# A change to a kernel

A Trainium2 kernel in Tile. Each change is traced through the code before it is run; then its result is given, and at the end why.

## The inputs

From the reference program:

~~~python
kernel_name = 'mk_conv_attn_hybrid_d2_conv_nchw256_9d83c4'
~~~

The reference program's inputs, by name, type and shape:

~~~text
x: float32 [4, 256, 32, 32]
L0_conv_norm_w: float32 [256]
L0_conv_norm_b: float32 [256]
L0_conv_skip_scale: float32 [1]
L0_conv_m_inw: float32 [4, 256, 64]
L0_conv_m_convw: float32 [4, 128, 4]
L0_conv_m_convb: float32 [4, 128]
L0_conv_m_xpw: float32 [4, 36, 128]
L0_conv_m_dtw: float32 [4, 128, 4]
L0_conv_m_dtb: float32 [4, 128]
L0_conv_m_alog: float32 [4, 128, 16]
L0_conv_m_d: float32 [4, 128]
L0_conv_m_outw: float32 [4, 64, 128]
L0_conv_qdw_w: float32 [4, 64, 3]
L0_conv_qdw_b: float32 [4]
L0_conv_qpw_w: float32 [4, 4, 1]
L0_conv_qpw_b: float32 [4]
L0_conv_rdw_w: float32 [256, 1, 3]
L0_conv_rdw_b: float32 [256]
L0_conv_rpw_w: float32 [256, 256, 1]
L0_conv_rpw_b: float32 [256]
L0_conv_fdw_w: float32 [512, 1, 3]
L0_conv_fdw_b: float32 [512]
L0_conv_fpw_w: float32 [256, 512, 1]
L0_conv_fpw_b: float32 [256]
L0_conv_lc_w: float32 [256, 1, 3]
L0_conv_lc_b: float32 [256]
L0_conv_attn_inw: float32 [768, 256]
L0_conv_attn_inb: float32 [768]
L0_conv_attn_outw: float32 [256, 256]
L0_conv_attn_outb: float32 [256]
L0_conv_lgn_w: float32 [256]
L0_conv_lgn_b: float32 [256]
L0_conv_fc_w: float32 [256, 512]
L0_conv_fc_b: float32 [256]
L0_conv_dwc_w: float32 [256, 1, 3, 3]
L0_conv_dwc_b: float32 [256]
L0_conv_proj_w: float32 [256, 256]
L0_conv_proj_b: float32 [256]
L1_attn_Wq: float32 [256, 256]
L1_attn_bq: float32 [256]
L1_attn_Wk: float32 [256, 256]
L1_attn_bk: float32 [256]
L1_attn_Wv: float32 [256, 256]
L1_attn_bv: float32 [256]
L1_ffn_gate_w: float32 [256, 16]
L1_ffn_gate_b: float32 [16]
L1_ffn_w1: float32 [16, 256, 512]
L1_ffn_w2: float32 [16, 256, 512]
L1_ffn_w3: float32 [16, 512, 256]
~~~

## The kernel

This version passes the check below. Parts that the changes do not touch are left out, as marked.

~~~python
import contextlib
import numpy as np
import concourse.bacc as bacc
import concourse.bass as bass
import concourse.tile as tile
from concourse import mybir
from concourse.bass_utils import run_bass_kernel_spmd
F32 = mybir.dt.float32
BF16 = mybir.dt.bfloat16
AF = mybir.ActivationFunctionType
ALU = mybir.AluOpType
AX = mybir.AxisListType
PSUM = bass.MemoryType.PSUM
B, C, HH, WW = 4, 256, 32, 32
N = HH * WW
NP = N + 2
P = 128
CT = C // P
NT = N // P
NB, DM, DIN, DS, DTR, K = 4, 64, 128, 16, 4, 4
NH, HD = 8, 32
NE, HID = 16, 512
DB, XL = P // DS, K - 1
# ... lines 24 to 31 left out
QSCALE = 1.0 / HD**0.5
# ... lines 33 to 129 left out
class Plan:
# ... lines 131 to 133 left out
        self.main, self.fill, self.low = {}, {}, {}
        self.writer, self.readers = {}, {}
        self.banks, self.position, self.count, self.spare = [], -1, 0, (1, 2)
# ... lines 137 to 140 left out
        bank = Bank()
# ... lines 142 to 145 left out
    def beside(self, first, middle, last, low=False):
# ... lines 147 to 157 left out
    def add(self, engine, ns, emit, reads=(), writes=(), bank=None, take=False, give=False, pos=None, lag=0, crit=False, tiled=False):
        reads, writes = list(reads), list(writes)
        banks = bank if isinstance(bank, list) else [] if bank is None else [bank]
        for bank in banks:
            (reads if give or engine != "PE" else writes).extend(bank.keys)
        deps = []
        for k in reads:
            if k in self.writer:
                deps.append(self.writer[k])
        for k in writes:
            deps.extend(self.readers.get(k, ()))
            if k in self.writer:
                deps.append(self.writer[k])
        op = dict(
            engine=engine, ns=ns, emit=emit, deps=deps, banks=banks, take=take, give=give, pos=pos, lag=lag,
            end=None, at=None, n=self.count, other=None, second=None, glued=False, crit=crit, tiled=tiled,
        )
        self.count += 1
        for bank in banks:
            bank.ops.append(op)
        for k in reads:
            self.readers.setdefault(k, []).append(op)
        for k in writes:
            self.writer[k], self.readers[k] = op, []
        if self.group is None:
            self.stage = op["at"] = self.stage if pos is None else pos
            self.main.setdefault(engine, []).append(op)
        else:
            self.group.append(op)
            self.side.setdefault(engine, []).append(op)
        return op
    def choose(self, e, now, best, start):
# ... lines 190 to 193 left out
        late = self.position - f[1]["at"]
# ... lines 195 to 199 left out
    def run(self):
        time = dict.fromkeys(self.LATENCY, 0.0)
# ... lines 202 to 247 left out
        while left:
            choices = []
            for e in time:
                pick = self.choose(e, time[e], best, start)
                pick, kind = pick if pick is not None else (None, None)
                low = best(e, self.low.get(e, ()), "low", 40, lambda op: op["at"] <= self.position)
# ... lines 254 to 296 left out
            for bank in op["banks"] if op["give"] else ():
# ... lines 298 to 303 left out
        self.time = time
class Steady(Plan):
    TURN = 93
    LATENCY = {"PE": 210, "DVE": 120, "ACT": 145, "POOL": 110, "SP": 100}
    OVER = {"PE": 400, "DVE": 400, "ACT": 350, "POOL": 0, "SP": 0}
# ... lines 309 to 324 left out
def body(tc, g, out):
    nc = tc.nc
    act, mm = nc.scalar.activation, nc.tensor.matmul
    ts, tt, stt = nc.vector.tensor_scalar, nc.vector.tensor_tensor, nc.vector.scalar_tensor_tensor
    HALVES = (slice(0, 512), slice(512, 1024))
# ... lines 330 to 332 left out
    with pool("const", 1) as cp, pool("dram", 1, space=bass.MemoryType.DRAM) as drp, contextlib.ExitStack() as late:
# ... lines 334 to 338 left out
        ident, grp, avg = cst[:, 0:P], cst[:, P : 2 * P], cst[:, 2 * P : 3 * P]
        c0 = 3 * P
        iota = cst[:, c0 : c0 + NE]
        before, ones = cst[:, c0 + NE : c0 + NE + P], cst[:, c0 + NE + P : c0 + NE + 2 * P]
        c0 += NE + 2 * P
        tok2, itile, ipart = cst[:, c0 : c0 + TT], cst[:, c0 + TT : c0 + TT + NTILE], cst[:, c0 + TT + NTILE : c0 + TT + NTILE + 1]
        strip = cst[:, c0 + TT + NTILE + 1 :]
        vec = load("vec", [P, VCOLS])
        def V(name, j=0, n=1):
            return vec[:, VOFF[name] + j : VOFF[name] + j + n]
# ... lines 349 to 357 left out
        xmp = late.enter_context(pool("xm", 1))
        XM = []
        for b in range(B):
            t = xmp.tile([P, CT, XL + N + 1], F32, tag=f"xm{b}", name=f"xm{b}")
            nc.gpsimd.memset(t[:, :, 0:XL], 0.0)
            nc.gpsimd.memset(t[:, :, XL + N :], 0.0)
            XM.append(t)
        NJ = DIN // DB
        order = [(nb, b) for b in range(B) for nb in range(NB)]
        NBLK = NJ * len(order)
        with pool("mconst", 1) as mc, pool("front", 1) as fp, pool("dts", 2, space=bass.MemoryType.DRAM) as dsp, pool(
            "mps", 1, space=PSUM
        ) as mps:
            m_cu = mc.tile([P, CT, K, DIN], F32, tag="m_cu", name="m_cu")
# ... lines 372 to 377 stand in the diff
                q0 = (nb % 2) * DM
                return slice(q0, q0 + DM), XM[b][q0 : q0 + DM, nb // 2]
            def big():
                return mps.tile([P, N], F32, tag="mm", name="mm")
            def front(n):
                nb, b = order[n]
                rows_in, xb = block(nb, b)
                r = state[n] = {}
                def project(part):
                    if part == 0:
                        r["pu"] = big()
                    h = HALVES[part // 2]
                    for k in range(part % 2 * 2, part % 2 * 2 + 2):
                        mm(r["pu"][:, h], m_cu[rows_in, nb // 2, k], xb[:, k + h.start : k + h.stop], start=k == 0, stop=k == K - 1)
                def silu():
                    r["u"] = fp.tile([P, N], F32, tag="u", name="u", bufs=3)
                    act(r["u"], r["pu"], AF.Silu, bias=V("convb", nb), scale=1.0)
                def project_dt():
                    r["pdt"] = big()
                    for h in HALVES:
                        mm(r["pdt"][:, h], m_wdt[:, nb, :], r["u"][:, h], start=True, stop=True)
                def exps():
                    e = r["e"] = fp.tile([P, N], F32, tag="e", name="e")
                    dt = r["dt"] = fp.tile([P, N], F32, tag="dt", name="dt")
                    act(e, r["pdt"], AF.Abs, bias=V("dtb", nb), scale=1.0)
                    act(dt, r["pdt"], AF.Relu, bias=V("dtb", nb), scale=1.0)
                    act(e, e, AF.Exp, scale=-1.0)
                    act(r["pdt"], e, AF.Identity, bias=one, scale=1.0)
                def rest():
                    stt(r["e"], r["pdt"], -1.0, r["e"], ALU.add, ALU.subtract)
                    nc.gpsimd.tensor_tensor(r["dt"], r["dt"], r["e"], ALU.subtract)
# ... lines 409 to 415 left out
                def part1():
                    p = r["parts"] = fp.tile([P, 3, N], BF16, tag="parts", name="parts")
                    nc.scalar.copy(p[:, 0], r["e"])
                    nc.gpsimd.tensor_tensor(r["e"], r["e"], p[:, 0], ALU.subtract)
                def part2():
                    p = r["parts"]
                    nc.scalar.copy(p[:, 1], r["e"])
                    nc.gpsimd.tensor_tensor(p[:, 2], r["e"], p[:, 1], ALU.subtract)
# ... lines 424 to 431 left out
                def spread(c):
                    p = big()
# ... lines 434 to 436 left out
                    nc.scalar.copy(t, p)
                return [(i - 5, lambda i=i: project(i)) for i in range(4)] + [
# ... lines 439 to 441 left out
            def gate(n):
                nb, b = order[n]
                rows_in, xb = block(nb, b)
                p = big()
                for h in HALVES:
                    mm(p[:, h], m_in[rows_in, nb // 2, DIN:], xb[:, XL + h.start : XL + h.stop], start=True, stop=True)
                state[n]["sz"] = fp.tile([P, N], F32, tag="sz", name="sz")
                act(state[n]["sz"], p, AF.Silu)
            def gated(n):
# ... lines 451 to 453 left out
                else:
                    nc.scalar.copy(u, pY)
            def times_gate(n):
                nc.gpsimd.tensor_tensor(state[n]["u"], state[n]["u"], state[n]["sz"], ALU.mult)
            def project_out(n, i):
                nb, b = order[n]
                if i == 0:
                    state[n]["po"] = big()
                po, h = state[n]["po"], HALVES[i]
                two = m_out[:, nb // 2 * 2 : nb // 2 * 2 + 2].rearrange("p n d -> p (n d)")
                mm(po[:, h], sdiag, XM[b][:, nb // 2, XL + h.start : XL + h.stop], start=True, stop=False)
                mm(po[:, h], two, state[n]["u"][:, h], start=False, stop=True)
            def store(n):
                nb, b = order[n]
                rows_out, xb = block(nb, b)
                nc.scalar.copy(xb[:, XL : XL + N], state[n]["po"][rows_out])
            def module_gate(b, step):
                q12 = late_gate[0]
                if step == 0:
                    if b == 0:
                        nc.gpsimd.memset(q12, 0.0)
                    p = big()
                    for h in HALVES:
                        for k in range(CT):
                            mm(p[:96, h], qdw[:, k, :], XM[b][:, k, XL + h.start : XL + h.stop], start=k == 0, stop=k == CT - 1)
                    for j in range(3):
                        rows_j = slice(32 * j, 32 * j + NB)
                        act(
                            q12[rows_j, 2 - j : 2 - j + N], p[rows_j], AF.Identity,
                            bias=V("qdw_b")[rows_j] if j == 1 else 0.0, scale=1.0,
                        )
                else:
                    k, t = step - 1, late_gate[1]
                    p = big()
                    for h in HALVES:
                        mm(p[:, h], qpw[:, k * P : (k + 1) * P], q12[:, 1 + h.start : 1 + h.stop], start=True, stop=True)
                    act(t, p, AF.Sigmoid, bias=V("qpw_b", k), scale=1.0)
            def module(b, k):
                x = XM[b][:, k, XL : XL + N]
# ... lines 493 to 495 left out
            with pool("scan", 6) as sp, pool("yps", 1, space=PSUM) as yps, pool("dps", 2, space=PSUM) as dps, pool("lnA", 1) as wp:
                pre = Plan()
                first = [dps.tile([P, N], F32, tag="dBu", name="dBu") for i in range(2)]
                third = yps.tile([P, N], F32, tag="y", name="pY")
                pre.banks = [t[:, h] for t in first for h in HALVES] + [third[:, 0:512]]
                pg = third[:, 512 : 512 + 2 * B * CT].rearrange("p (b i k) -> p b i k", b=B, i=2)
                add, pre.spare, pre.slack, pre.split = pre.add, (2, 3), 700, True
                pre.between = lambda: mm(third[:, N - P :], ident, ident, start=True, stop=True)
                xs = [[sp.tile([P, N], F32, tag="hs", name="hs") for k in range(CT)] for b in range(B - 1)]
                for b in range(B - 1, B):
                    t = wp.tile([P, CT, N], F32, tag=f"xs{b}", name=f"xs{b}")
                    xs.append([t[:, k] for k in range(CT)])
# ... lines 508 to 514 stand in the diff
                m_in = load("m_in", [P, CT, 2 * DIN], where=mc)
                nc.sync.dma_start(out=convr, in_=g["convr"])
                m_xp = load("m_xp", [DTR, NB, DIN], where=mc)
                m_dt = load("m_dt", [DTR, NB, DIN], where=mc)
                pickf = fp.tile([P, N], F32, tag="sz", name="sz")[:96, : 32 // DB * P].rearrange("k (j p) -> k j p", p=P)
                nc.sync.dma_start(out=pickf, in_=g["pick"].rearrange("k (j p) -> k j p", j=32 // DB))
                m_bc = load("m_bc", [P, NB, 2 * P], where=mc)
                for b in range(1, B):
                    for k in range(CT):
                        nc.sync.dma_start(out=xs[b][k], in_=g["x"][b, k * P : (k + 1) * P])
                m_out = load("m_out", [P, NB, DM], where=mc)
# ... lines 526 to 536 left out
                smalls = wp.tile([P, B, 3, NT], F32, tag="smalls", name="smalls")
                def XS(b, ks=range(CT), hs=range(2)):
                    return [("xs", b, k, h) for k in ks for h in hs]
                def XN(b, ks=range(CT), hs=range(2)):
                    return [("xn", b, k, h) for k in ks for h in hs]
                def small_root(r, v, tmp):
                    ts(v, v, EPS, None, ALU.add)
                    nc.vector.tensor_copy(r, v.bitcast(mybir.dt.int32))
                    ts(tmp.bitcast(mybir.dt.int32), r, -0.5, float(0x5F3759DF), ALU.mult, ALU.add)
# ... lines 546 to 550 left out
                def normalise(b):
                    x, r = xs[b], roots[b]
                    sq = dst = XM[b][:, :, XL : XL + N]
                    cols = slice(b * CT, (b + 1) * CT)
                    mine = [("gn", b)]
                    for k in range(CT):
                        j = b * CT + k
                        add("DVE", 1170, lambda k=k, j=j: nc.vector.tensor_reduce(sums[:, j : j + 1], x[k], AX.X, ALU.add), XS(b, [k]), [("sum", b, k)])
                    add("PE", 350, lambda: mm(pg[:, b, 0], grp, sums[:, cols], start=True, stop=True), [("sum", b, k) for k in range(CT)], mine)
                    add("DVE", 160, lambda: ts(nmean[:, cols], pg[:, b, 0], -1.0, None, ALU.mult), mine, mine)
                    for k in range(CT):
                        j = b * CT + k
                        add(
                            "ACT", 1350, lambda k=k, j=j: act(sq[:, k], x[k], AF.Square, bias=nmean[:, j : j + 1], scale=1.0, accum_out=ssq[:, j : j + 1]),
                            mine + XS(b, [k]), XN(b, [k]) + [("ssq", b, k)],
                        )
                    add("PE", 350, lambda: mm(pg[:, b, 1], grp, ssq[:, cols], start=True, stop=True), [("ssq", b, k) for k in range(CT)], mine)
                    def scale():
                        nc.vector.tensor_copy(gvar[:, cols], pg[:, b, 1])
                        small_root(grstd[:, cols], gvar[:, cols], gtmp[:, cols])
                    add("DVE", 2100, scale, mine, mine)
                    for k in range(CT):
                        j = b * CT + k
                        add(
                            "DVE", 820, lambda k=k, j=j: ts(x[k], x[k], nmean[:, j : j + 1], grstd[:, j : j + 1], ALU.add, ALU.mult),
                            mine + XS(b, [k]), XS(b, [k]),
                        )
                    for h in range(2):
                        bank = pre.bank()
                        def mean(h=h, bank=bank):
                            for k in range(CT):
                                mm(bank.t, avg, x[k][:, HALVES[h]], start=k == 0, stop=k == CT - 1)
                        add("PE", 1720, mean, XS(b, hs=[h]), (), bank, take=True)
                        for k in range(CT):
                            add(
                                "DVE", 690, lambda k=k, h=h, bank=bank: tt(x[k][:, HALVES[h]], x[k][:, HALVES[h]], bank.t, ALU.subtract),
                                XS(b, [k], [h]), XS(b, [k], [h]), bank, give=k == CT - 1,
                            )
                    for h in range(2):
# ... lines 590 to 623 stand in the diff
                                "DVE", 690, lambda h=h: tt(dst[:, 0, HALVES[h]], x[0][:, HALVES[h]], banks[h].t, ALU.mult),
                                XS(b, [0], [h]) + banks[h].keys, XN(b, [0], [h]),
                            )
                            add(
                                "ACT", 580, lambda h=h: act(dst[:, 0, HALVES[h]], dst[:, 0, HALVES[h]], AF.Identity, bias=V("norm_b", 0), scale=V("norm_w", 0)),
# ... lines 629 to 660 stand in the diff
                            mm(bank.t[:, nb * DIN : (nb + 1) * DIN], m_xp[:, nb], m_dt[:, nb], start=True, stop=True)
                    add("PE", 2000, low_rank, (), (), bank, take=True)
                    add("DVE", 690, lambda: nc.vector.tensor_copy(m_wdt, bank.t.rearrange("p (n d) -> p n d", n=NB)), (), ["m_wdt"], bank, give=True)
                    add("DVE", 420, lambda: nc.vector.tensor_copy(pick, pickf), (), ["pick"])
                    for nb in range(NB):
                        add("DVE", 150, lambda nb=nb: ts(ddiag[:, nb], ident, V("dd", nb), None, ALU.mult))
                    add("DVE", 150, lambda: ts(sdiag, ident, V("skip"), None, ALU.mult))
                    add("ACT", 1540, lambda: act(aneg, V("alog", 0, NB * DS), AF.Exp), (), ["aneg"])
                    add("DVE", 200, lambda: ts(aneg, aneg, -1.0, None, ALU.mult), ["aneg"], ["aneg"])
                def first_front():
                    r = state[0] = {}
                    rows_in, xb = block(0, 0)
                    for name, bufs, tag in (("u", 3, "u"), ("e", 1, "e"), ("dt", 1, "dt"), ("B", 2, "bc0"), ("C", 2, "bc1")):
                        r[name] = fp.tile([P, N], F32, tag=tag, name=tag, bufs=bufs)
                    p = r["parts"] = fp.tile([P, 3, N], BF16, tag="parts", name="parts")
                    U = r["U"] = fp.tile([96, 4, N], BF16, tag="U", name="U", bufs=2)
                    r["ds"] = dsp.tile([NJ, DB, N], F32, tag="ds", name="ds")
                    u, e, dt = r["u"], r["e"], r["dt"]
                    for h, H in enumerate(HALVES):
                        bank = pre.bank()
# ... lines 681 to 688 stand in the diff
                        add("PE", 860, lambda h=h, H=H: mm(pd[h].t, m_wdt[:, 0, :], u[:, H], start=True, stop=True), [("u", h), "m_wdt"], (), pd[h], take=True)
                    for h, H in enumerate(HALVES):
                        add("ACT", 570, lambda h=h, H=H: act(e[:, H], pd[h].t, AF.Abs, bias=V("dtb", 0), scale=1.0), pd[h].keys, [("e", h)])
                        add("ACT", 570, lambda h=h, H=H: act(dt[:, H], pd[h].t, AF.Relu, bias=V("dtb", 0), scale=1.0), pd[h].keys, [("dt", h)])
                    for h, H in enumerate(HALVES):
                        add("ACT", 570 + 1280 * (h == 0), lambda h=h, H=H: act(e[:, H], e[:, H], AF.Exp, scale=-1.0), [("e", h)], [("e", h)])
                        add("DVE", 690, lambda h=h, H=H: ts(pd[h].t, e[:, H], 1.0, None, ALU.add), [("e", h)] + pd[h].keys, pd[h].keys)
                        add("DVE", 690, lambda h=h, H=H: stt(e[:, H], pd[h].t, -1.0, e[:, H], ALU.add, ALU.subtract), pd[h].keys + [("e", h)], [("e", h)])
                        add("POOL", 1180, lambda h=h, H=H: nc.gpsimd.tensor_tensor(dt[:, H], dt[:, H], e[:, H], ALU.subtract), [("e", h), ("dt", h)], [("dt", h)])
                    for h, H in enumerate(HALVES):
                        add("ACT", 580 + 1280 * (h == 0), lambda h=h: act(pd[h].t, pd[h].t, AF.Ln), pd[h].keys, pd[h].keys)
                        add("DVE", 690, lambda h=h, H=H: tt(dt[:, H], dt[:, H], pd[h].t, ALU.add), [("dt", h)] + pd[h].keys, [("dt", h)], pd[h], give=True)
                    add("SP", 900, lambda: nc.sync.dma_start(out=r["ds"].rearrange("j d n -> (j d) n"), in_=dt), [("dt", 0), ("dt", 1)], ["ds"], lag=2000)
                    for h, H in enumerate(HALVES):
                        add("DVE", 640, lambda H=H: tt(e[:, H], dt[:, H], u[:, H], ALU.mult), [("dt", h), ("u", h)], [("e", h)])
                        add("ACT", 570, lambda H=H: nc.scalar.copy(p[:, 0, H], e[:, H]), [("e", h)], [("p", 0, h)])
                        add("DVE", 640, lambda H=H: tt(e[:, H], e[:, H], p[:, 0, H], ALU.subtract), [("e", h), ("p", 0, h)], [("e", h)])
                        add("ACT", 570, lambda H=H: nc.scalar.copy(p[:, 1, H], e[:, H]), [("e", h)], [("p", 1, h)])
                        add("DVE", 640, lambda H=H: tt(p[:, 2, H], e[:, H], p[:, 1, H], ALU.subtract), [("e", h), ("p", 1, h)], [("p", 2, h)])
                    for q in range(3):
                        for t in range(4):
                            engine, queue = ("SP", nc.sync) if t < 2 else ("POOL", nc.gpsimd)
# ... lines 711 to 714 left out
                    for c in range(2):
                        for h, H in enumerate(HALVES):
                            bank = pre.bank()
                            add("PE", 860, lambda c=c, H=H, bank=bank: mm(bank.t, m_bc[:, 0, c * P : (c + 1) * P], u[:, H], start=True, stop=True), [("u", h)], (), bank, take=True)
                            add("ACT", 580, lambda c=c, H=H, bank=bank: nc.scalar.copy(r["BC"[c]][:, H], bank.t), (), [("bc", c, h)], bank, give=True)
# ... lines 720 to 722 left out
                def fetch(t):
                    if t < NBLK:
                        dAs[t] = sp.tile([P, N], F32, tag="dA", name="dA", bufs=5)
                        nc.sync.dma_start(out=dAs[t], in_=state[t // NJ]["ds"][which(t)].unsqueeze(0).to_broadcast([DS, DB, N]))
                def decay(t):
                    if t < NBLK:
                        c = order[t // NJ][0] * NJ + which(t)
                        act(dAs[t], dAs[t], AF.Exp, scale=aneg[:, c : c + 1])
# ... lines 731 to 733 left out
                        dBus[t] = dps.tile([P, N], F32, tag="dBu", name="dBu")
# ... lines 735 to 760 left out
                behind = []
                for b in range(B):
                    add("SP", 0, lambda: None, (), XS(b), lag=(9500, 13000, 16000, 19000)[b])
# ... lines 764 to 768 left out
                    add("SP", 900, lambda t=t: fetch(t), ["ds"], [("dA", t)], lag=3000)
                add("ACT", 2400, lambda: decay(0), [("dA", 0), "aneg"], [("dA", 0)])
                add("PE", 1720, lambda: select(0), [("U", q, t) for q in range(3) for t in range(4)] + ["pick"], [("dBu", 0)])
                for t in range(1, 3):
                    add("ACT", 1150, lambda t=t: decay(t), [("dA", t), "aneg"], [("dA", t)])
                add("PE", 1720, lambda: select(1), [("U", q, t) for q in range(3) for t in range(4)] + ["pick"], [("dBu", 1)])
                with pre.beside(-1, -1, -1, low=True):
                    for b in range(1, B):
                        normalise(b)
# ... lines 778 to 784 stand in the diff
                    for t in range(NBLK + 4):
                        n, j = t // NJ, t % NJ
                        if t < NBLK:
                            r = state[n]
                            dBu = dBus.pop(t)
                            tt(dBu, dBu, r["B"], ALU.mult)
                            hs = hss[t] = sp.tile([P, N], F32, tag="hs", name="hs")
                            nc.vector.tensor_tensor_scan(hs, dAs.pop(t), dBu, 0.0, ALU.mult, ALU.add)
# ... lines 793 to 804 left out
                        for i, step in behind:
# ... lines 806 to 809 left out
                        last = n == len(order)
                        for i in range(2):
                            if n > 0 and j == (3 if last else 8 + i):
                                project_out(n - 1, i)
                        if n > 0 and j == (3 if last else 9):
                            store(n - 1)
                        if not last and j == 10:
# ... lines 817 to 821 left out
        X = [t[:, :, XL : XL + N] for t in XM]
        plan = Steady()
        plan.rather_act, plan.early = 300, 100
        rp = late.enter_context(pool("route", 1))
# ... lines 826 to 829 left out
        with pool("sets", 1) as wp, pool("work", 1) as kp, pool("ps2", 1, space=PSUM) as ps:
            sets, wbufs = [], []
            for s in range(2):
                both = [wp.tile([P, 2 * CT * n], F32, tag=f"b{s}{j}", name=f"b{s}{j}") for j, n in enumerate((N, NP))]
# ... lines 834 to 850 left out
            rss = [kp.tile([P, CT, NT, 4], F32, tag=f"rs{i}", name=f"rs{i}") for i in range(2)]
            swaps = [kp.tile([P, 512], F32, tag=f"qs{i}", name=f"qs{i}") for i in range(2)]
            sts = [kp.tile([P, 4, CT], F32, tag=f"st{i}", name=f"st{i}") for i in range(2)]
            small = kp.tile([P, 16 + B * CT], F32, tag="small", name="small")
            fcb, projb, inbq, qbias, wmean, grb = small[:, 0:2], small[:, 2:4], small[:, 4:6], small[:, 6:8], small[:, 8:12], small[:, 16:]
            S = [ps.tile([P, N], F32, tag=f"s{i}", name=f"s{i}") for i in range(2)]
            plan.banks = [ps.tile([P, 512], F32, tag=f"k{i}", name=f"k{i}") for i in range(4)]
# ... lines 858 to 860 left out
            def BK(b, j, ks=range(CT), hs=range(2)):
                return [(b % 2, j, k, h) for k in ks for h in hs]
            def keys_of(b, j):
                return lambda ks=range(CT), hs=range(2): BK(b, j, ks, hs)
# ... lines 865 to 867 left out
            def taps(b, dst, dkeys, src, skeys, wname, bname, k):
                plan.either(
                    1050, 725, lambda: act(dst, src[:, 1 : 1 + N], AF.Identity, bias=V(bname, k), scale=V(wname, 3 * k + 1)),
                    lambda: ts(dst, src[:, 1 : 1 + N], V(wname, 3 * k + 1), V(bname, k), ALU.mult, ALU.add), skeys, dkeys,
                )
                for o in (0, 2):
                    add(
                        "DVE", 1195, lambda o=o: stt(dst, src[:, o : o + N], V(wname, 3 * k + o), dst, ALU.mult, ALU.add),
                        skeys + dkeys, dkeys,
                    )
            def matmuls(bank, w, m, parts, h, keys):
                for k in range(len(parts)):
                    def emit(k=k):
                        mm(bank.t, w[:, k, m * P : (m + 1) * P], parts[k][:, HALVES[h]], start=k == 0, stop=k == len(parts) - 1)
                    add("PE", 859, emit, keys[k], (), bank, take=k == 0)
            def prepare():
                bank = plan.bank()
                def bias():
# ... lines 886 to 890 left out
                banks = [plan.bank() for _ in range(CT)]
# ... lines 892 to 897 left out
                    add("DVE", 400, lambda i=i: nc.vector.tensor_copy(fcw[:, CT + i, :], banks[i].t[:, 0:C]), (), ["fcw"], banks[i], give=True)
# ... lines 899 to 931 left out
                add("DVE", 150, lambda: nc.vector.tensor_copy(qbias, qb.t[:, 0:2]), (), ["qbias"], qb, give=True)
# ... lines 933 to 939 left out
                    add("DVE", 400, lambda i=i: nc.vector.tensor_copy(wq[:, i], joint[i].t[:, 0:C]), (), ["wq"], joint[i], give=True)
            def ahead_of(b):
                buf, xm = sets[b % 2], XM[b]
# ... lines 943 to 948 left out
                for h in range(2) if b == B - 1 else ():
# ... lines 950 to 954 left out
                    def shifted(h=h, bank=bank):
                        for j in range(3):
                            rows_j, c0 = slice(32 * j, 32 * j + NB), HALVES[h].start + 2 - j
                            act(
                                q12[rows_j, c0 : c0 + 512], bank.t[rows_j], AF.Identity,
                                bias=V("qdw_b")[rows_j] if j == 1 else 0.0, scale=1.0,
# ... lines 961 to 977 left out
                        add("POOL", 2350, lambda k=k: nc.gpsimd.tensor_tensor(X[b][:, k], X[b][:, k], buf[1][:, k], ALU.mult), BK(b, 1, [k]), KX(b, [k]))
# ... lines 979 to 990 left out
                xs, xm2 = mid(b, 3), mid(b, 2)
# ... lines 992 to 1010 left out
                def heads(*ms):
                    for m in ms:
                        for h in range(2):
# ... lines 1014 to 1017 left out
                            def evict(on_act, m=m, h=h, j=j, k=k, bank=bank, crossed=crossed):
                                dst, bias, scale = mid(b, j)[k], inbq[:, m : m + 1] if m < CT else V("inb", m), QSCALE if m < CT else 1.0
# ... lines 1020 to 1054 left out
            def attention(n):
# ... lines 1056 to 1062 left out
                if n < B * per:
                    b, qt, k, two = where(n)
# ... lines 1065 to 1078 left out
                    for i in range(2):
                        u = (2 * n + i) % 8
                        add(
                            "DVE", 1130, lambda i=i, u=u: nc.vector.tensor_reduce(nms[u], S[i], AX.X, ALU.max, negate=True),
# ... lines 1083 to 1085 left out
                        add(
                            "ACT", 1100, lambda i=i, u=u, hd=hd: act(
                                prs[u % 4], S[i], AF.Exp, bias=nms[u], scale=1.0, accum_out=rss[b % 2][:, k, qt, hd : hd + 1]
                            ), [("s", i, 0), ("s", i, 1), ("nm", u)], [("pr", u % 4), ("rs", b % 2)], crit=True,
                        )
                def turn(i):
                    b, qt, k, two = where(n - 1)
                    u, m = (2 * (n - 1) + i) % 4, (n - 1) // 2 % 2
                    for half in range(2):
                        bank = plan.bank()
                        def transpose(half=half, bank=bank):
                            for j in range(4):
                                c0 = half * 512 + j * P
                                nc.tensor.transpose(bank.t[:, j * P : (j + 1) * P], prs[u][:, c0 : c0 + P], ident)
                        add("PE", 440, transpose, [("pr", u)], (), bank, take=True)
                        dst = pTs[m][half][:, 2 * two + i]
                        plan.either(
                            470, 598, lambda dst=dst, bank=bank: nc.scalar.copy(dst, bank.t), lambda dst=dst, bank=bank: nc.vector.tensor_copy(dst, bank.t),
                            (), [("pT", m, half, two, i)], bank, give=True,
                        )
                def weigh():
                    b, qt, k, jh = where(n - 3)
# ... lines 1108 to 1120 left out
                    add("PE", 1011, weighted, [("pT", m, jh, t, i) for t in range(2) for i in range(2)] + BK(b, 0, [jh]), (), bank, take=jh == 0, tiled=True)
                    dst = mid(b, 2)[k][:, qt * P : (qt + 1) * P]
                    if jh == 1:
                        plan.either(
                            145, 195, lambda: nc.scalar.copy(dst, bank.t[:, 0:P]), lambda: nc.vector.tensor_copy(dst, bank.t[:, 0:P]),
                            (), BK(b, 2, [k], [qt // 4]), bank, give=True,
# ... lines 1127 to 1133 left out
            def normalised(parts, keys, sq, sqkeys, r, rkey, groups, last=False):
                for hs in groups:
                    cols = slice(HALVES[hs[0]].start, HALVES[hs[-1]].stop)
                    n = len(hs)
                    for k in range(CT):
                        add("ACT", 75 + 450 * n, lambda k=k, cols=cols: act(sq[k][:, cols], parts[k][:, cols], AF.Square), keys([k], hs), sqkeys([k], hs))
                    banks = {h: plan.bank() for h in hs}
                    if not last:
                        add(
                            "POOL", 1180 * n, lambda cols=cols: nc.gpsimd.tensor_tensor(sq[0][:, cols], sq[0][:, cols], sq[1][:, cols], ALU.add),
                            sqkeys(hs=hs), sqkeys([0], hs),
                        )
                    def var(hs=hs, banks=banks):
                        for h in hs:
                            for k in range(CT if last else 1):
                                mm(banks[h].t, avg, sq[k][:, HALVES[h]], start=k == 0, stop=last <= k)
                    add("PE", (1720 if last else 860) * n, var, sqkeys(hs=hs), (), list(banks.values()), take=True)
                    def first(hs=hs, cols=cols, banks=banks):
                        for h in hs:
                            act(r[:, HALVES[h]], banks[h].t, AF.Ln, bias=eps, scale=1.0)
                        act(r[:, cols], r[:, cols], AF.Exp, scale=-0.5)
                    add("ACT", 1540 + 1000 * n, first, [k for x in banks.values() for k in x.keys], [rkey])
                    tmp = sq[0]
                    add("DVE", 30 + 560 * n, lambda cols=cols: stt(tmp[:, cols], r[:, cols], -0.5, r[:, cols], ALU.mult, ALU.mult), [rkey], sqkeys([0], hs))
                    for h in hs:
                        add(
                            "DVE", 600, lambda h=h, banks=banks: stt(tmp[:, HALVES[h]], banks[h].t, EPS, tmp[:, HALVES[h]], ALU.add, ALU.mult),
                            sqkeys([0], [h]), sqkeys([0], [h]), banks[h], give=True,
                        )
                    add("DVE", 30 + 560 * n, lambda cols=cols: stt(r[:, cols], tmp[:, cols], 1.5, r[:, cols], ALU.add, ALU.mult), [rkey] + sqkeys([0], hs), [rkey])
                    for k in range(CT):
                        add(
                            "DVE" if last else "POOL", (640 if last else 1180) * n,
                            lambda k=k, cols=cols: (nc.vector if last else nc.gpsimd).tensor_tensor(parts[k][:, cols], parts[k][:, cols], r[:, cols], ALU.mult),
                            [rkey] + keys([k], hs), keys([k], hs),
                        )
            def after_of(b):
                buf, rs, st = sets[b % 2], rss[b % 2], sts[b % 2]
                oT, xo, xd = mid(b, 2), mid(b, 0), mid(b, 2)
                add("DVE", 480, lambda: nc.vector.reciprocal(rs, rs), [("rs", b % 2)], [("rs", b % 2)])
                for k in range(CT):
                    rx = buf[1][:, k].rearrange("p (t h d) -> p t h d", t=NT, h=4)
                    add("ACT", 940, lambda k=k, rx=rx: nc.scalar.copy(rx, rs[:, k].unsqueeze(3).to_broadcast([P, NT, 4, HD])), [("rs", b % 2)], BK(b, 1, [k]))
                    for h in range(2):
                        bank = plan.bank()
# ... lines 1179 to 1186 stand in the diff
                        )
                parts = [X[b][:, k] for k in range(CT)] + oT
                for h in range(2):
                    for m in range(CT):
                        bank = plan.bank()
                        keys = [KX(b, [k], [h]) + ["fcw"] for k in range(CT)] + [BK(b, 2, [k], [h]) for k in range(CT)]
                        matmuls(bank, fcw, m, parts, h, keys)
                        plan.either(
                            590, 600, lambda m=m, h=h, bank=bank: act(xo[m][:, HALVES[h]], bank.t, AF.Identity, bias=fcb[:, m : m + 1], scale=1.0),
                            lambda m=m, h=h, bank=bank: ts(xo[m][:, HALVES[h]], bank.t, fcb[:, m : m + 1], None, ALU.add),
                            ["fcb"], BK(b, 0, [m], [h]), bank, give=True,
# ... lines 1198 to 1200 left out
                def gelu():
                    for k in range(CT):
                        act(xo[k], xo[k], AF.Gelu, bias=V("lgn_b", k), scale=V("lgn_w", k), accum_out=st[:, 0, k : k + 1])
                key = [("st", b % 2)]
                add("ACT", 3870, gelu, BK(b, 0), BK(b, 0) + key)
                add("DVE", 100, lambda: ts(st[:, 0], st[:, 0], -1.0 / N, None, ALU.mult), key, key)
                def squares():
                    for k in range(CT):
                        act(buf[1][:, k], xo[k], AF.Square, bias=st[:, 0, k : k + 1], scale=1.0, accum_out=st[:, 1, k : k + 1])
                add("ACT", 2280, squares, BK(b, 0) + key, BK(b, 1) + key)
                add("DVE", 100, lambda: ts(st[:, 1], st[:, 1], 1.0 / N, None, ALU.mult), key, key)
                def root():
                    act(st[:, 2], st[:, 1], AF.Ln, bias=eps, scale=1.0)
                    act(st[:, 2], st[:, 2], AF.Exp, scale=-0.5)
                add("ACT", 1720, root, key, key)
# ... lines 1216 to 1220 left out
                for k in range(CT):
                    add(
                        "DVE", 845, lambda k=k: ts(
                            xi[:, 1 : 1 + HH, 1 : 1 + WW], xo[k].rearrange("p (h w) -> p h w", h=HH),
                            st[:, 0, k : k + 1], st[:, 2, k : k + 1], ALU.add, ALU.mult,
                        ), BK(b, 0, [k]) + key, ["xi"],
                    )
                    for j in range(9):
                        def conv(k=k, j=j):
                            d3 = xd[k].rearrange("p (h w) -> p h w", h=HH)
                            src = xi[:, j // 3 : j // 3 + HH, j % 3 : j % 3 + WW]
                            wj = V("dwc_w", 9 * k + j)
                            if j == 0:
                                ts(d3, src, wj, V("dwc_b", k), ALU.mult, ALU.add)
                            else:
                                stt(d3, src, wj, d3, ALU.mult, ALU.add)
                        add("DVE", 1200, conv, ["xi"] + BK(b, 2, [k]), BK(b, 2, [k]))
                for h in range(2):
                    bank = plan.bank()
                    add(
                        "POOL", 1050, lambda h=h: nc.gpsimd.tensor_tensor(xo[0][:, HALVES[h]], xd[0][:, HALVES[h]], xd[1][:, HALVES[h]], ALU.add),
                        BK(b, 2, hs=[h]), BK(b, 0, [0], [h]),
                    )
                    add("PE", 860, lambda h=h, bank=bank: mm(bank.t, avg, xo[0][:, HALVES[h]], start=True, stop=True), BK(b, 0, [0], [h]), (), bank, take=True)
                    for k in range(CT):
                        add(
                            "DVE", 600, lambda k=k, h=h, bank=bank: tt(xd[k][:, HALVES[h]], xd[k][:, HALVES[h]], bank.t, ALU.subtract),
                            BK(b, 2, [k], [h]), BK(b, 2, [k], [h]), bank, give=k == CT - 1,
                        )
                normalised(xd, keys_of(b, 2), xo, keys_of(b, 0), rstd, "rstd", [range(2)])
                for m in range(CT):
                    for h in range(2):
                        bank = plan.bank()
                        matmuls(bank, projw, m, xd, h, [BK(b, 2, [k], [h]) + ["projw"] for k in range(CT)])
# ... lines 1255 to 1261 left out
            def place(name):
# ... lines 1263 to 1268 left out
                return mid(s, j), lambda ks=range(CT), hs=range(2): BK(s, j, ks, hs)
            homes = [
                dict(ln=(0, 3), sq=(0, 1), q=(0, 1), v=(0, 0), ln2=(0, 2), sq2="e"),
                dict(ln=(1, 1), sq="f", q=(1, 3), v="g", ln2="f", sq2=(1, 0)),
                dict(ln=(0, 3), sq="e", q=(0, 1), v=(0, 0), ln2="e", sq2=(0, 2)),
                dict(ln=(1, 2), sq=(1, 0), q=(1, 3), v=(1, 0), ln2="f", sq2=(1, 1)),
# ... lines 1275 to 1279 left out
            HT = NT // 2
            def centred(src, skeys, dst, dkeys, hs):
                for h in hs:
                    bank = plan.bank()
                    add(
                        "POOL", 1210, lambda h=h: nc.gpsimd.tensor_tensor(dst[0][:, HALVES[h]], src[0][:, HALVES[h]], src[1][:, HALVES[h]], ALU.add),
# ... lines 1286 to 1296 left out
            def l1_before(b):
# ... lines 1298 to 1301 left out
                dst, dk = home["q"]
# ... lines 1303 to 1311 left out
                for u in range(NT // 2):
# ... lines 1313 to 1319 left out
                    dst = homes[b]["v"][0][u // 2][:, u % 2 * 2 * C : (u % 2 + 1) * 2 * C].rearrange("p (t c) -> p t c", c=C)
# ... lines 1321 to 1325 left out
            def l1_attention(i):
                if i < B * NT:
                    b, qt = i // NT, i % NT
# ... lines 1329 to 1335 left out
                        "DVE", 1135, lambda: nc.vector.tensor_reduce(nms[i % 8], S[i % 2], AX.X, ALU.max, negate=True),
# ... lines 1337 to 1342 left out
                if 0 <= i - 1 < B * NT:
                    u = (i - 1) % 2
                    for half in range(2):
                        bank = plan.bank()
                        def transpose(half=half, bank=bank):
                            for j in range(4):
                                c0 = half * 512 + j * P
                                nc.tensor.transpose(bank.t[:, j * P : (j + 1) * P], prs[u][:, c0 : c0 + P], ident)
                        add("PE", 440, transpose, [("pr", u)], (), bank, take=True)
                        dst = pTs[0][0][:, 2 * u + half]
# ... lines 1353 to 1379 left out
            def l1_after(b, half):
# ... lines 1381 to 1399 left out
                def each(a):
                    return a.unsqueeze(1).to_broadcast([P, HT, NE])
# ... lines 1402 to 1600 left out
            def experts(plan, *parts):
# ... lines 1602 to 1617 left out
                last, adds = {}, []
# ... lines 1619 to 1646 left out
                        "DVE", 331, lambda xT=xT, px=px: nc.vector.tensor_copy(xT, px.t[:, 0 : CT * TS].rearrange("p (k t) -> p k t", k=CT)),
# ... lines 1648 to 1687 left out
                d["slot"] = kp.tile([P, 2, HT], mybir.dt.int32, tag=f"slot{i}", name=f"slot{i}")
# ... lines 1689 to 1771 left out
~~~

## The check

Each version is built for the chip and then run in the instruction-level simulator with its race detector on. The run must end, and the outputs must be finite and agree with the reference within bounds. A version can fail by a data race, a semaphore race, a deadlock, NaN or inf, wrong values, a read of memory that it has not written, or a refusal by the build. The simulator fills memory that was never written with NaN and refuses most reads of bytes that still belong to an earlier tile. Tile gives a tile its slot at its first write; tiles of one tag take their slots in the order in which the code first writes them, while other ready work may be reordered; a deadlock over slots is found when the kernel is built. The race detector takes semaphore waits and drains, with what follows from them, as order. Queue order serves between TensorE's matmuls and transposes, except in the row-tile case below; on another engine it does not order a compute instruction's write after an earlier compute instruction's read, whatever the distance. It also counts as data races, when nothing orders them, two engines on one PSUM bank and 32-partition quadrant, reads included; two matmuls from different row tiles of one tiling mode into one bank and quadrant; and two Pool instructions in which different Q7 cores both read or both write the same 16 partitions, the cores being counted from each operand's start partition. A wait on an engine's compute instruction covers its earlier compute instructions. Most reads of SBUF or PSUM bytes last written under another tensor's name are refused, padding included.

## Change 1, to the kernel above

~~~diff
--- before.py
+++ after.py
@@ -372,6 +372,7 @@
             m_wdt = mc.tile([P, NB, DIN], F32, tag="m_wdt", name="m_wdt")
             pick = mc.tile([96, 32 // DB, P], BF16, tag="pick", name="pick")
             aneg = mc.tile([P, NB * DS], F32, tag="aneg", name="aneg")
+            m_first = mc.tile([P, K, DIN], F32, tag="m_first", name="m_first")
             ddiag = mc.tile([P, NB, P], F32, tag="ddiag", name="ddiag")
             sdiag = mc.tile([P, P], F32, tag="sdiag", name="sdiag")
             def block(nb, b):
@@ -508,7 +509,7 @@
                     late_gate.append(t.rearrange("p k n -> p (k n)")[:96, 0:NP])
                 convr = sp.tile([P, N], F32, tag="dA", name="dA", bufs=5).rearrange("p (t k d) -> p t k d", t=CT, k=K)
                 roots = [sp.tile([P, N], F32, tag="dA", name="dA", bufs=5) for b in range(2)]
-                roots += [wp.tile([P, N], F32, tag="r", name="r")] * 2
+                roots += [None, wp.tile([P, N], F32, tag="r", name="r")]
                 late_gate.append(roots[-1])
                 for k in range(CT):
                     nc.sync.dma_start(out=xs[0][k], in_=g["x"][0, k * P : (k + 1) * P])
@@ -590,34 +591,57 @@
                         for k in range(CT):
                             add("ACT", 580, lambda k=k, h=h: act(sq[:, k, HALVES[h]], x[k][:, HALVES[h]], AF.Square), XS(b, [k], [h]), XN(b, [k], [h]))
                     small = smalls[:, b]
-                    last = b == B - 1
                     bank = pre.bank()
-                    def var():
+                    W = 512 // NT
+                    def var(t):
                         for j in range(NT):
                             for k in range(CT):
-                                mm(
-                                    third[:, 520 + j : 521 + j] if last else bank.t[:, j : j + 1],
-                                    sq[:, k, j * P : (j + 1) * P], avg[:, 0:1], start=k == 0, stop=k == CT - 1,
-                                )
+                                mm(t[:, j * W : (j + 1) * W], sq[:, k, j * P : (j + 1) * P], avg[:, 0:W], start=k == 0, stop=k == CT - 1)
+                    def each(t):
+                        return t[:, 0:512].rearrange("p (j w) -> p j w", w=W)[:, :, 0]
                     def root():
-                        nc.vector.tensor_copy(small[:, 0], third[:, 520 : 520 + NT] if last else bank.t[:, 0:NT])
                         small_root(small[:, 1], small[:, 0], small[:, 2])
-                    if last:
-                        behind.extend([(0, var), (1, root)])
-                        return
-                    add("PE", 3500, var, XN(b), (), bank, take=True)
-                    add("DVE", 2100, root, (), [("small", b)], bank, give=True)
+                    def copied_root():
+                        nc.vector.tensor_copy(small[:, 0], each(bank.t))
+                        root()
                     def diagonal():
                         (nc.gpsimd if b else nc.vector).tensor_tensor(
                             r.rearrange("p (j t) -> p j t", t=P), ident.unsqueeze(1).to_broadcast([P, NT, P]),
                             small[:, 1].unsqueeze(2).to_broadcast([P, NT, P]), ALU.mult,
                         )
-                    add("POOL" if b else "DVE", 2350 if b else 1270, diagonal, [("small", b)], [("r", min(b, 2))])
+                    def replicate_late():
+                        p = big()
+                        for h in HALVES:
+                            mm(p[:, h], ones, r[:, h], start=True, stop=True)
+                        nc.scalar.copy(r, p)
+                    def times_root(k):
+                        nc.gpsimd.tensor_tensor(dst[:, k], x[k], r, ALU.mult)
+                    def affine(k):
+                        act(dst[:, k], dst[:, k], AF.Identity, bias=V("norm_b", k), scale=V("norm_w", k))
+                    def late(*ts):
+                        steps = [replicate_late] + [lambda k=k, f=f: f(k) for k in range(CT) for f in (times_root, affine)]
+                        behind.extend(zip(ts, steps))
+                    if b == B - 1:
+                        def var_late():
+                            p = big()
+                            var(p)
+                            nc.scalar.copy(small[:, 0], each(p))
+                        behind.extend([(8, var_late), (10, root), (11, diagonal)])
+                        late(26, 27, 28, 29, 30)
+                        return
+                    add("PE", 3500, lambda: var(bank.t), XN(b), (), bank, take=True)
+                    add("DVE", 2100, copied_root, (), [("small", b)], bank, give=True)
+                    if b == B - 2:
+                        r = dst[:, CT - 1]
+                        add("POOL", 2350, diagonal, [("small", b)], XN(b, [CT - 1]))
+                        late(9, 10, 11, 12, 13)
+                        return
+                    add("POOL" if b else "DVE", 2350 if b else 1270, diagonal, [("small", b)], [("r", b)])
                     banks = [pre.bank() for h in range(2)]
                     def replicate():
                         for h in range(2):
                             mm(banks[h].t, ones, r[:, HALVES[h]], start=True, stop=True)
-                    add("PE", 1740, replicate, [("r", min(b, 2))], (), banks, take=True)
+                    add("PE", 1740, replicate, [("r", b)], (), banks, take=True)
                     for h in range(2):
                         if b == 0:
                             add(
@@ -629,32 +653,19 @@
                                 XN(b, [0], [h]), XN(b, [0], [h]),
                             )
                     for h in range(2):
-                        add("ACT", 580, lambda h=h: nc.scalar.copy(r[:, HALVES[h]], banks[h].t), (), [("r", min(b, 2))], banks[h], give=True)
+                        add("ACT", 580, lambda h=h: nc.scalar.copy(r[:, HALVES[h]], banks[h].t), (), [("r", b)], banks[h], give=True)
                     for k in range(b == 0, CT):
-                        add("POOL", 2350, lambda k=k: nc.gpsimd.tensor_tensor(dst[:, k], x[k], r, ALU.mult), XS(b, [k]) + [("r", min(b, 2))], XN(b, [k]))
+                        add("POOL", 2350, lambda k=k: nc.gpsimd.tensor_tensor(dst[:, k], x[k], r, ALU.mult), XS(b, [k]) + [("r", b)], XN(b, [k]))
                         add(
                             "ACT", 1150, lambda k=k: act(dst[:, k], dst[:, k], AF.Identity, bias=V("norm_b", k), scale=V("norm_w", k)),
                             XN(b, [k]), XN(b, [k]),
                         )
-                def diagonal():
-                    nc.gpsimd.tensor_tensor(
-                        roots[-1].rearrange("p (j t) -> p j t", t=P), ident.unsqueeze(1).to_broadcast([P, NT, P]),
-                        smalls[:, B - 1, 1].unsqueeze(2).to_broadcast([P, NT, P]), ALU.mult,
-                    )
-                def replicate():
-                    p = big()
-                    for h in HALVES:
-                        mm(p[:, h], ones, roots[-1][:, h], start=True, stop=True)
-                    nc.scalar.copy(roots[-1], p)
-                def times_root(k):
-                    nc.gpsimd.tensor_tensor(XM[B - 1][:, k, XL : XL + N], xs[B - 1][k], roots[-1], ALU.mult)
-                def affine(k):
-                    t = XM[B - 1][:, k, XL : XL + N]
-                    act(t, t, AF.Identity, bias=V("norm_b", k), scale=V("norm_w", k))
                 def weights():
+                    nc.gpsimd.memset(m_first, 0.0)
                     def taps():
                         tt(m_cu, m_in[:, :, 0:DIN].unsqueeze(2).to_broadcast([P, CT, K, DIN]), convr, ALU.mult)
                     add("DVE", 1270, taps, XS(0), ["m_cu"])
+                    add("ACT", 700, lambda: nc.scalar.copy(m_first[0:DM], m_cu[0:DM, 0]), ["m_cu"], ["m_first"])
                     bank = pre.bank()
                     def low_rank():
                         for nb in range(NB):
@@ -681,8 +692,8 @@
                         for part in range(2):
                             def project(part=part, H=H, bank=bank):
                                 for k in (2 * part, 2 * part + 1):
-                                    mm(bank.t, m_cu[rows_in, 0, k], xb[:, k + H.start : k + H.stop], start=k == 0, stop=k == K - 1)
-                            add("PE", 1720, project, XN(0, [0], range(h + 1)) + ["m_cu"], (), bank, take=part == 0)
+                                    mm(bank.t, m_first[:, k], XM[0][:, 0, k + H.start : k + H.stop], start=k == 0, stop=k == K - 1)
+                            add("PE", 1720, project, XN(0, [0], range(h + 1)) + ["m_first"], (), bank, take=part == 0)
                         add("ACT", 580 + 1280 * (h == 0), lambda H=H, bank=bank: act(u[:, H], bank.t, AF.Silu, bias=V("convb", 0), scale=1.0), (), [("u", h)], bank, give=True)
                     pd = [pre.bank() for h in range(2)]
                     for h, H in enumerate(HALVES):
@@ -778,7 +789,6 @@
                     for i, step in fronts[1]:
                         if i < 0:
                             add("PE" if i < -1 else "ACT", 1720 if i < -1 else 1150, step, XN(0, [0]) + ["m_cu"], ["mm"])
-                behind += [(3, diagonal), (6, replicate), (13, lambda: times_root(0)), (14, lambda: affine(0)), (15, lambda: times_root(1)), (16, lambda: affine(1))]
                 with tc.manual_schedule():
                     pre.run()
                 with tc.manual_schedule():
@@ -1179,8 +1189,8 @@
                         def share(k=k, h=h, bank=bank):
                             for qt in range(4):
                                 c0 = HALVES[h].start + qt * P
-                                mm(bank.t[:, qt * P : (qt + 1) * P], buf[1][:, k, c0 : c0 + P], ident, start=True, stop=True)
-                        add("PE", 892, share, BK(b, 1, [k], [h]), (), bank, take=True)
+                                nc.tensor.transpose(bank.t[:, qt * P : (qt + 1) * P], buf[1][:, k, c0 : c0 + P], ident)
+                        add("PE", 440, share, BK(b, 1, [k], [h]), (), bank, take=True)
                         add(
                             "DVE", 600, lambda k=k, h=h, bank=bank: tt(oT[k][:, HALVES[h]], oT[k][:, HALVES[h]], bank.t, ALU.mult),
                             BK(b, 2, [k], [h]), BK(b, 2, [k], [h]), bank, give=True,
~~~

### Trace

**Step 1. The hunks in order.**
- `m_first`, a new `[P, K, DIN]` F32 tile in `mc`: 4·128·4 = 2048 bytes per partition.
- `roots[2]` becomes `None`. `roots[3]` is the lone `wp` tile with tag `r`.
- `normalise`: `var` writes 64 columns per token tile and the `third[:, 520..]` target goes. Batch 3's late steps run at trips 8, 10, 11 and 26–30, with `big()` at 8 and 26. Batch 2 keeps its diagonal in `XM[2][:, 1]` and finishes at trips 9–13.
- `weights`: a Pool memset of `m_first` and an ACT copy into rows 0–63.
- `first_front`: the first projection contracts over 128 rows.
- The old `behind +=` list is removed.
- `share` uses `nc.tensor.transpose` in place of a matmul with `ident`.

**Step 2. Is `m_first` fully written, and are its extra rows harmless?** `nc.gpsimd.memset(m_first, 0.0)` writes all 128 partitions when `weights` runs. Then `nc.scalar.copy(m_first[0:DM], m_cu[0:DM, 0])` copies `[64, 4, 128]` to `[64, 4, 128]`. The plan orders it behind `m_cu` and ahead of the matmul by the key `"m_first"`, and Tile tracks Pool to ACT on the tile.

Rows 64–127 multiply `XM[0][64:128, 0, ...]` by zero, so those values must be finite. For h=0 the columns reach k + 512 = 515 exclusive, which is XL + 512. Columns 0–2 come from the early memset; columns 3–514 come from `normalise(0)` on all 128 partitions, covered by `XN(0, [0], range(h + 1))`. For h=1, columns 512 to 1026 are covered by both halves. The sum equals the 64-row one.

**Step 3. The new `var`.** W = 512 // 8 = 64. Trip j=0 writes columns 0:64, j=4 writes 256:320, j=7 writes 448:512, all in one bank. Operands are `sq[:, k, 128 tokens]` as stationary and `avg[:, 0:64]` as moving, giving `[128, 64]`.

`start=k == 0` clears the bank's written bits each j. The Trainium skill's PSUM page warns that a second open group would be spoilt by that. Here group j has both k matmuls issued before group j+1 starts, so nothing open is cleared. `each` then takes columns 0, 64, ..., 448, shape `[P, 8]`, matching `small[:, 0]`. Column 0 is the same column of `avg` that the old line used. In `var_late` only the first 512 columns of `p` are written and only those are read.

**Step 4. Names.** `late(*ts)` shadows `ts` only inside `late`, which calls no vector op. The local `late` does not disturb the outer ExitStack. `r` is rebound for batch 2 before any closure using it runs. Five times and five steps are zipped: replicate, times 0, affine 0, times 1, affine 1.

**Step 5. Batch 2's diagonal inside `XM[2][:, 1]`.** This place also holds `sq[:, 1]`, which `var` reads. `diagonal` writes `XN(b, [CT - 1])`, so it depends on `var` as a reader of `XN(b)`; `Plan.add` collects `self.readers` for that key. At trip 9 `replicate_late` reads it and copies the replicated root back over it. Trip 10 forms `dst[:, 0]` from it. Trip 12 forms `dst[:, 1] = x[1] * r` with r the same address, equal start and step, elementwise and in place. Nothing needs r afterwards. Batch 2 is first used by `front(8)`, whose projections come five trips ahead of block 7, near trip 107, far past 13.

**Step 6. Can `big()` at trips 8, 9 and 26 block on a held `mm` tile?** That tag has one slot, and a tile held across trips would give a PE wait on a later PE instruction. NJ = 16. `front`'s projections sit at offsets −5 to −2, and the −1 step is on ACT: trips 11–15 of a block. `project_out` holds `po` over j=8 and j=9, only when `n > 0`. In block 0 those two trips have no `po`, and later blocks must have the tag free there for `po`; trips 8 and 9 fit.

Trip 26 is j=10 of block 1: `po` was stored at j=9 and projections begin at j=11. What runs at `j == 10` is left out; `gate` allocates and drains its tile in one call, as `replicate_late` does, so two such calls merely queue. The middle offsets of `front` are left out, but the j=8 use of `po` bounds anything held there.

**Step 7. Do the `hs` slots run out?** `xs[0..2]` take all six `hs` slots. Previously all six were free after `pre.run()`; now `xs[2][0]` is read at trip 10 and `xs[2][1]` at trip 12. If slots rotated strictly, the scan at trip 4 would wait for trip 10. Slots come from the free ones, though, and batches 0 and 1 return four before the loop.

How long an `hs` tile lives is in left-out lines. The loop ends at `NBLK + 4`, and the last block's output is stored at j=3, so the reader of the scan of trip t comes by trip t+3. With lag 3, trip 4 holds tiles 1, 2, 3 plus the new one: four. That fits exactly at worst, if each trip takes one `hs` tile, as the printed allocation shows.

**Step 8. Batch 3's storage.** `roots[3]` is filled at 11, replicated at 26, read at 27 and 29. `late_gate` reuses that tile and `xs[3]` after batch 0's blocks, at trip 64 or later. `small[:, 0]` is written by ACT at 8 and read by `root` at 10; the `third` columns it once used are no longer touched by `var` or `root`, which removes a neighbour of `pY`. `XM[3]` is first needed near trip 171.

**Step 9. Row tiles and banks.** The first projection moves from 64 rows to 128, so it shares its row tile with the other full matmuls. `front(1)` uses rows 64–127 in `mm`, but each new `mm` tile waits for the release of the last by its readers, so no two row tiles overlap in that bank.

**Step 10. The transposes in `share`.** `buf[1]` and the bank are F32, 128×128 each, four to a bank. An fp32 transpose writes its elements at their own addresses and nothing accumulates; `in.T @ ident` equals the old product. The `take` and `give` are unchanged.

**Step 11. Space.** Growth is 2 KiB per partition; the total cannot be formed from the printed lines.

**Step 12. Weighing.** No certain fault appears. The riskiest access is the late read of `xs[2]` while `hs` tiles rotate; `range(NBLK + 4)`, with the last store at j=3, bounds their life to what four slots hold. A deadlock there, or lack of space, remains the main doubt. The forecast is a pass.

Verdict before the run: it passes the check (chance of passing: 80 in 100).

### Result

The version deadlocked.

~~~text
DeadlockException: Deadlock detected!
Tile dBu_692 (needed by I-693, InstMatmult from kernel.py::747) is waiting for a slot of tag 'dBu' (without tag= or offset=, a tile's tag is its name) of pool 'dps' (bufs=2); all of that tag's slots are held by dBu_664, dBu_678.
Tile hs_689 (needed by I-690, InstTensorScalarPtr from kernel.py::802) is waiting for a slot of tag 'hs' (without tag= or offset=, a tile's tag is its name) of pool 'scan' (bufs=6); all of that tag's slots are held by hs_124, hs_125, hs_635, hs_645, hs_661, hs_675.
Tile dA_717 (needed by I-718, InstDMACopy from kernel.py::737) is waiting for a slot of tag 'dA' (without tag= or offset=, a tile's tag is its name) of pool 'scan' (bufs=5); all of that tag's slots are held by dA_641, dA_655, dA_670, dA_681, dA_699.
If the tiles on a line above must be live at the same time, raise bufs= for their tag or give some of them another tag.
  line 1778, in kernel: with tile.TileContext(nc) as tc:
~~~

## Trying a fix

The scan's `hs_689` is refused a slot: `hs` has six, held by `hs_124`, `hs_125` and four later scan tiles. The first two are `xs[2]`. With the change, `late(9, 10, 11, 12, 13)` postpones their reads, `times_root(0)` and `times_root(1)`, to trips 10 and 12, so four slots remain, and likely trip 4's scan needs a fifth before the oldest goes. The waits of `dBu_692` and `dA_717` likely follow from the blocked scan. A repair must release `xs[2]` within `pre.run()` without another tile. After `var`, both halves of `XM[2]` are free: `x` can be copied there, if the diagonal goes to the `r` tile. Batch 3's `diagonal` at trip 11 would then overwrite a root still read at 12, so it moves to 14.

~~~diff
--- before.py
+++ after.py
@@ -510,5 +510,5 @@
                 convr = sp.tile([P, N], F32, tag="dA", name="dA", bufs=5).rearrange("p (t k d) -> p t k d", t=CT, k=K)
                 roots = [sp.tile([P, N], F32, tag="dA", name="dA", bufs=5) for b in range(2)]
-                roots += [None, wp.tile([P, N], F32, tag="r", name="r")]
+                roots += [wp.tile([P, N], F32, tag="r", name="r")] * 2
                 late_gate.append(roots[-1])
                 for k in range(CT):
@@ -616,5 +616,5 @@
                         nc.scalar.copy(r, p)
                     def times_root(k):
-                        nc.gpsimd.tensor_tensor(dst[:, k], x[k], r, ALU.mult)
+                        nc.gpsimd.tensor_tensor(dst[:, k], dst[:, k] if b == B - 2 else x[k], r, ALU.mult)
                     def affine(k):
                         act(dst[:, k], dst[:, k], AF.Identity, bias=V("norm_b", k), scale=V("norm_w", k))
@@ -627,5 +627,5 @@
                             var(p)
                             nc.scalar.copy(small[:, 0], each(p))
-                        behind.extend([(8, var_late), (10, root), (11, diagonal)])
+                        behind.extend([(8, var_late), (10, root), (14, diagonal)])
                         late(26, 27, 28, 29, 30)
                         return
@@ -633,6 +633,7 @@
                     add("DVE", 2100, copied_root, (), [("small", b)], bank, give=True)
                     if b == B - 2:
-                        r = dst[:, CT - 1]
-                        add("POOL", 2350, diagonal, [("small", b)], XN(b, [CT - 1]))
+                        for k in range(CT):
+                            add("ACT", 1150, lambda k=k: nc.scalar.copy(dst[:, k], x[k]), XS(b, [k]), XN(b, [k]))
+                        add("POOL", 2350, diagonal, [("small", b)], [("r", b)])
                         late(9, 10, 11, 12, 13)
                         return
~~~

Both copies run in `pre.run()`, behind `var` through the `XN` keys, so all six `hs` slots are free for the scans, as before the change. No tile is added. The shared `r` tile serves batch 2 until trip 12 and batch 3 from trip 14; Tile orders the accesses. The in-place multiply keeps addresses equal. Remaining risks are the `mm` tile at trips 8, 9 and 26, whose neighbours are partly left out, and a fault hidden behind the deadlock. Chance of passing: 80 in 100.

The patched version passed the check.

The pass confirms that freeing `xs[2]` before the loop cures the deadlock; the patched version was not run on a chip. The readers of the scan tiles stand in left-out lines, but the message bears out the fifth slot in "likely trip 4's scan needs a fifth", though not the trip: `hs_635`, `hs_645`, `hs_661` and `hs_675` are all still held when `hs_689` is refused, and the printed loop takes one `hs` tile per trip. "A repair must release `xs[2]` within `pre.run()`" is too strong: a release before the short slot is needed would do. The price is two more ACT copies and a later `diagonal` for batch 3; given up is the diagonal in `XM[2]`. No printed twin needs mending.

## Why change 1 failed

Tile frees a slot only after all of its tile's accesses. Under `tc.manual_schedule()`, which fixes the order on each engine, a scan therefore cannot take a slot whose last reader is queued behind work that depends on that scan. Before the change only batch `B - 1` ran late, and its `xs` is a `wp` tile; batch 2 finished in the plan and left every `hs` slot to the loop.

On a chip. The build stops while the instructions are being ordered, so no program exists and nothing reaches a chip.

The trace in hindsight. Step 7 reached the right place and miscounted. It said "the reader of the scan of trip t comes by trip t+3" and "With lag 3, trip 4 holds tiles 1, 2, 3 plus the new one: four." The last scan is at trip NBLK-1, and the last `project_out` and `store` run at `j == 3` of the block after, trip NBLK+3. That is four trips later, so the printed lines bound the lag only at 4. At trip 4 tiles 0 to 3 may all be live, and with the new one that makes five for four slots.

Step 7 had also found that batch 2's tiles are read at trips 10 and 12, so the whole margin rested on that subtraction. Step 12 repeated "bounds their life to what four slots hold", which does not follow for the same reason. Its remaining doubt, a deadlock there, was the actual fault.

To carry over. When a change moves the last read of a preloaded tile into a loop that allocates the same tag, count the tag's slots at each trip up to that read, with the lag of the loop's own readers. Where those readers are not shown, take the longest lag the loop bounds allow, measured from the last allocating trip (NBLK-1 here, not NBLK). A count that does not fit under that bound is a doubt and not yet a proof of deadlock.
